# A change to a kernel

A Trainium2 kernel in raw Bass. Each change is traced through the code before it is run; then its result is given, and at the end why.

## The inputs

From the reference program:

~~~python
kernel_name = 'mk_perceiver_d1_seqx_r4_239a18'
~~~

The reference program's inputs, by name, type and shape:

~~~text
x: float32 [16, 64, 1024]
ctx_4096: float32 [16, 1024, 1024]
L0_xattn_x1_scale: float32 [1]
L0_xattn_x1_zp: float32 [1]
L0_xattn_x2_scale: float32 [1]
L0_xattn_x2_zp: float32 [1]
L0_attn_qkv_w: float32 [1024, 3072]
L0_attn_qkv_b: float32 [3072]
L0_attn_out_w: float32 [1024, 1024]
L0_attn_out_b: float32 [1024]
L0_ffn_W: float32 [1024, 1024]
L0_ffn_bias: float32 [1024]
L0_ffn_A: float32 [16, 16, 1024]
L0_ffn_Bf: float32 [16, 1024, 16]
L0_ffn_coeffs: float32 [16]
L0_ffn_scales: float32 [16]
~~~

## The kernel

This version passes the check below. Parts that the changes do not touch are left out, as marked.

~~~python
from contextlib import ExitStack
import numpy as np
import concourse.bass as bass
from concourse import mybir
P = 128
BATCH, SEQ, DM = 16, 64, 1024
CTX = 1024
HEADS, DH = 32, 32
HALF = DH // 2
PAIRS = BATCH // 2
KC = DM // P
NT = 512
RANK = 256
CHUNKS = 2 * CTX // P
GROUPS = 4
HPG = HEADS // GROUPS
EPS = 1e-5
MASK_SEL, MASK_VAL = 51.0, -1304.0
QMAX = 255.0
QMID = 128.0
XSC, WSC, CSC = 64.0, 64.0, 16.0
CODE_BASE = 1024.0
CODE_PAIR = 9.473556003354462e+21
RAW, RING = 2, 6
# ... lines 25 to 30 stand in the diff
ACT = mybir.ActivationFunctionType
AX = mybir.AxisListType
C_ID, C_COS, C_SIN, C_SCAL, C_END = 0, 128, 160, 192, 196
H_ID, H_SEL, H_MASK, H_END = 0, 128, 256, 320
def build(nc, x, ctx_in, consts, consts16, scal, qkv_w, out_w, bias_rows, out_bias, ffn_wt, ffn_bias, lora_a, lora_b, lora_w, out):
    x_pair = x.rearrange("(i b) t d -> i (b t) d", b=2)
    out_pair = out.rearrange("(i b) t d -> i (b t) d", b=2)
    ctx_v = ctx_in.rearrange("(i b) (c p) n -> i b c p n", b=2, p=P)
    x2_dram = nc.dram_tensor("x2_scratch", (PAIRS, P, DM), F32, kind="Internal").ap()
    es = ExitStack()
    with es:
        def sb(name, shape, dt):
            return es.enter_context(nc.sbuf_tensor(name, shape, dt))
        def sem(name):
            return es.enter_context(nc.semaphore(name))
        wq = sb("wq", [P, 2, KC, 3 * DM], F16)
        wo = sb("wo", [P, 2, KC, DM], F16)
        wq_h, wq_l = wq[:, 0, :, :], wq[:, 1, :, :]
        wo_h, wo_l = wo[:, 0, :, :], wo[:, 1, :, :]
        xa = sb("xa", [P, DM], F32)
        xb = sb("xb", [P, DM], F32)
        lnt = sb("lnt", [P, DM], F32)
        q1t = sb("q1t", [P, KC, 2, 2, SEQ], F16)
        xn_h = sb("xn_h", [P, KC, P], F16)
        xn_l = sb("xn_l", [P, KC, P], F16)
        raw = sb("raw", [P, RAW, DM], F32)
        code = sb("code", [P, RING, DM], F16)
        rope = sb("rope", [P, 4, NT], F32)
        at = sb("at", [P, 5 * DM], F32)
        cst = sb("cst", [P, C_END], F32)
        c16 = sb("c16", [P, H_END], F16)
        bias_t = sb("bias_t", [P, 2, NT], F16)
# ... lines 63 to 70 left out
        qc = sb("qc", [P, 6], F32)
# ... lines 72 to 87 left out
        uses = [len(range(n, CHUNKS, 3)) for n in range(3)]
# ... lines 89 to 92 left out
        cosb = cst[:, C_COS:C_COS + DH].unsqueeze(1).to_broadcast([P, NT // DH, DH])
        sin_lo = cst[:, C_SIN:C_SIN + HALF].unsqueeze(1).to_broadcast([P, NT // DH, HALF])
        sin_hi = cst[:, C_SIN + HALF:C_SIN + DH].unsqueeze(1).to_broadcast([P, NT // DH, HALF])
        ident16 = c16[:, H_ID:H_ID + P]
        row_of = c16[:, H_SEL:H_SEL + P]
        mask_rows = c16[:, H_MASK:H_MASK + SEQ].unsqueeze(1).to_broadcast([P, HPG, SEQ])
# ... lines 99 to 108 left out
        wt_early = raw[:, :, :].rearrange("p r (h n) -> p (r h) n", n=NT)
# ... lines 110 to 119 left out
        D = [es.enter_context(nc.psum_tensor(f"dense{n}", [P, NT], F32)) for n in range(2)]
        T = [es.enter_context(nc.psum_tensor(f"turn{n}", [P, NT], F32)) for n in range(2)]
        S = [es.enter_context(nc.psum_tensor(f"score{n}", [P, NT], F32)) for n in range(2)]
        XX = es.enter_context(nc.psum_tensor("cross", [P, 2 * NT], F32))
        X = [XX[:, n * NT:(n + 1) * NT] for n in range(2)]
        s_scal = sem("s_scal")
        s_cst = sem("s_cst")
        s_c16 = sem("s_c16")
        s_ones = sem("s_ones")
        s_orow = sem("s_orow")
        s_ospread = sem("s_ospread")
        s_outb = sem("s_outb")
        s_brow = sem("s_brow")
        s_bset = sem("s_bset")
        s_bhi = sem("s_bhi")
        s_blo = sem("s_blo")
        s_x0 = sem("s_x0")
        s_x = sem("s_x")
        s_x1 = sem("s_x1")
        s_xs = sem("s_xs")
        s_slot = [sem(f"s_slot{n}") for n in range(3)]
        s_ctx0 = [sem(f"s_ctx0_{n}") for n in range(CHUNKS)]
        s_w = [sem(f"s_w{n}") for n in range(W_ALL)]
        s_fill = sem("s_fill")
        s_whi = sem("s_whi")
        s_wlo = sem("s_wlo")
        s_dv = sem("s_dv")
        s_qc = sem("s_qc")
        s_a = sem("s_a")
        s_xn = sem("s_xn")
        s_xnhalf = sem("s_xnhalf")
        s_at = sem("s_at")
        s_ah = sem("s_ah")
        s_xt = sem("s_xt")
        s_xh = sem("s_xh")
        s_xl = sem("s_xl")
# ... lines 156 to 161 stand in the diff
        s_rt = sem("s_rt")
        s_qr = sem("s_qr")
        s_qkt = sem("s_qkt")
        s_qke = sem("s_qke")
        s_v = sem("s_v")
        s_sc = sem("s_sc")
        s_sub = sem("s_sub")
        s_exp = sem("s_exp")
        s_p = sem("s_p")
        s_pt = sem("s_pt")
        s_pte = sem("s_pte")
        s_pv = sem("s_pv")
        s_ch = sem("s_ch")
        s_cl = sem("s_cl")
        s_out = sem("s_out")
        s_o = sem("s_o")
        s_st = sem("s_st")
        s_lora = [sem(f"s_lora{n}") for n in range(4)]
        s_lw = sem("s_lw")
        s_lws = sem("s_lws")
        s_lhi = sem("s_lhi")
        s_llo = sem("s_llo")
        s_wt = [sem(f"s_wt{n}") for n in range(5)]
        s_fb = sem("s_fb")
        s_wf = sem("s_wf")
        s_wsum = sem("s_wsum")
        s_wfh = sem("s_wfh")
        s_wfl = sem("s_wfl")
        s_x2 = [sem(f"s_x2{n}") for n in range(2)]
        s_n3 = sem("s_n3")
# ... lines 192 to 201 left out
        def x_rows(i):
            return xa if isinstance(i, int) and i == 0 else xb
        def above(value):
            return not isinstance(value, int) or value > 0
        qkt_slot = [0, 2, 1, 3]
        def order(i):
            return (0, 1, 2, 3, 4, 5) if isinstance(i, int) and i == 0 else (0, 2, 1, 3, 4, 5)
        def merge_unit(u):
            return u % KC, slice(u // KC * NT, (u // KC + 1) * NT)
        def wt_unit(u):
            k, cols = merge_unit(u)
            if u < 4:
                return wt_early[:, u, :]
            return wt_lnt[:, u - 4, :] if u < 6 else wt[:, k, cols]
# ... lines 216 to 226 left out
        def chunk0_stage(c):
            return o_stage[c] if c < KC else k_stage[c - KC]
# ... lines 229 to 231 left out
            return slots[c if c < 3 else (c - 7) % 3].rearrange("p (a n) -> p a n", a=2)
        def weight_parts(j):
            kc, col = j % KC, j // KC
            both = wq[:, :, kc, col * DM:(col + 1) * DM] if col < 3 else wo[:, :, kc, :]
            return [both[:, n, :].rearrange("p (a n) -> p a n", a=2) for n in range(2)]
        @block.scalar
        def _(act):
            act.dma_start(cst[:, C_SCAL:C_END], scal).then_inc(s_scal, 16)
            act.dma_start(c16[:, :], consts16).then_inc(s_c16, 16)
            act.dma_start(cst[:, 0:C_SCAL], consts).then_inc(s_cst, 16)
            def bias_high():
                act.wait_ge(s_brow, 48)
                act.activation(bias_t[:, :, :].rearrange("p a n -> p (a n)"), bias_stage, ACT.Copy, scale=WSC).then_inc(s_bhi, 1)
            def bias_spread():
                act.wait_ge(s_ospread, 2)
                for n in range(2):
                    act.activation(outb[:, n * NT:(n + 1) * NT], S[n][:, :], ACT.Copy).then_inc(s_outb, 1)
            def weight_hi(j):
                act.wait_ge(s_w[j], 16)
                if 2 * KC <= j < W_QKV:
                    act.wait_ge(s_wlo, j - 2 * KC + 1)
                elif j > W_QKV:
                    act.wait_ge(s_out, 2)
                    act.wait_ge(s_wlo, j)
                act.activation(weight_parts(j)[0], staged(j), ACT.Copy, scale=WSC).then_inc(s_whi, 1)
            def quantise(i, c):
                if isinstance(i, int) and i == 0:
                    src = chunk0_stage(c)
                    act.wait_ge(s_ctx0[c], 16)
                else:
                    n = c % 3
# ... lines 263 to 269 stand in the diff
                if above(taken):
                    act.wait_ge(s_cmm, taken)
                low_bytes = code[:, c % RING, :].bitcast(U8T).rearrange("p (a n b) -> p a n b", a=2, b=2)[:, :, :, 0]
                if isinstance(i, int) and i == 0 and c == CHUNKS - 1:
                    low_bytes, src = low_bytes[:, 0, :], src[:, 0, :]
                act.activation(low_bytes, src, ACT.Identity, scale=qc[:, 1:2], bias=z2).then_inc(s_u8, 1)
            def x_high(i, e):
                act.wait_ge(s_xt, 2 * i + e + 1)
                act.activation(xn_h[:, 4 * e:4 * e + 4, :].rearrange("p k t -> p (k t)"), T[e][:, :],
                               ACT.Copy).then_inc(s_xh, 1)
            def a_high(i, e):
                act.wait_ge(s_at, 2 * i + e + 1)
                act.activation(q1t[:, 4 * e:4 * e + 4, :, 0, :],
                               T[e][:, :].rearrange("p (k b t) -> p k b t", k=4, b=2), ACT.Copy).then_inc(s_ah, 1)
            def qk_evac(i, j):
                act.wait_ge(s_qkt, 4 * i + j + 1)
                if j == 0 and not (isinstance(i, int) and i in (0, PAIRS - 1)):
                    act.wait_ge(s_xs, i + 2)
                act.activation(qkt[:, qkt_slot[order(i)[j]], :], T[j % 2][:, :], ACT.Copy).then_inc(s_qke, 1)
            def v_evac(i, n):
                act.wait_ge(s_qkv, 6 * i + 5 + n)
                act.activation(vv[:, n * NT:(n + 1) * NT], D[n][:, :], ACT.Copy, scale=1.0 / (XSC * WSC)).then_inc(s_v, 1)
            def exponent(i, g):
                act.wait_ge(s_sub, 4 * i + g + 1)
                act.activation(pr[:, g % 2, :], pr[:, g % 2, :], ACT.Exp).then_inc(s_exp, 1)
            def p_evac(i, g):
                act.wait_ge(s_pt, 4 * i + g + 1)
                if above(2 * i + g // 2):
                    act.wait_ge(s_pv, 2 * i + g // 2)
                act.activation(pt[:, g % 2, :], T[g % 2][:, :], ACT.Copy).then_inc(s_pte, 1)
            def c_high(i, half):
                act.wait_ge(s_pv, 2 * i + half + 1)
                ms, cols = slice(4 * half, 4 * half + 4), slice(half * NT // 2, (half + 1) * NT // 2)
                for b in range(2):
                    act.activation(c_h[:, ms, b * SEQ:(b + 1) * SEQ], S[b][:, cols].rearrange("p (m t) -> p m t", t=SEQ),
                                   ACT.Copy, scale=CSC).then_inc(s_ch, 1)
            def c_whole(half):
                act.wait_ge(s_pv, half + 1)
                ms, cols = slice(4 * half, 4 * half + 4), slice(half * NT // 2, (half + 1) * NT // 2)
                for b in range(2):
                    act.activation(c_full[:, ms, b * SEQ:(b + 1) * SEQ], S[b][:, cols].rearrange("p (m t) -> p m t", t=SEQ),
                                   ACT.Copy, scale=CSC * WSC).then_inc(s_cl, 1)
            def lora_high(n):
                act.wait_ge(s_lora[n], 16)
                if n == 0:
                    act.wait_ge(s_cmm, CHUNKS * PAIRS)
# ... lines 316 to 319 left out
            def merged_high(u):
                k, cols = merge_unit(u)
# ... lines 322 to 324 left out
                act.activation(wf_h[:, k, cols], wt_unit(u), ACT.Copy, scale=WSC).then_inc(s_wfh, 1)
# ... lines 326 to 444 left out
            bias_high()
            for c in range(4, 7):
                quantise(0, c)
            bias_spread()
            for c in range(7, CHUNKS):
                quantise(0, c)
            a_high(1, 0)
            a_high(1, 1)
            for j in range(6):
                weight_hi(j)
            x_high(0, 0)
            x_high(0, 1)
            first_pair()
            next_pair(1, True, True)
            with act.Fori(2, PAIRS - 2) as i:
                next_pair(i, True)
            next_pair(PAIRS - 2, False)
            last_pair(PAIRS - 1)
            def y_high(t, s):
                for e in range(2):
                    act.wait_ge(s_yt, 2 * t + e + 1)
                    act.activation(yn_h[s][:, 4 * e:4 * e + 4, :].rearrange("p k t -> p (k t)"), T[e][:, :],
                                   ACT.Copy).then_inc(s_yh, 1)
            y_high(0, 0)
            for u in range(8, 2 * KC):
                merged_high(u)
            y_high(1, 1)
            with act.Fori(1, PAIRS // 2) as j:
                for s in range(2):
                    y_high(2 * j + s, s)
# ... lines 475 to 480 stand in the diff
                n = c % 3
                if isinstance(i, int) and i == 1:
                    if c == 2:
                        sp.wait_ge(s_xt, 2)
                    elif 3 <= c < 7:
                        sp.wait_ge(s_wlo, c + 10)
                    elif 7 <= c < 10:
                        sp.wait_ge(s_u8, CHUNKS + c - 6)
                    elif c >= 10:
                        sp.wait_ge(s_u8, CHUNKS + c - 2)
                    sp.dma_start(chunk1_stage(c), ctx_v[i, c // KC, c % KC, :, :].rearrange("p (a n) -> p a n", a=2)).then_inc(s_ctx0[c], 16)
                    return
                if c == 2:
                    sp.wait_ge(s_xt, 2 * i)
                elif c >= 3:
                    sp.wait_ge(s_u8, CHUNKS * i + c - 2)
                else:
                    sp.wait_ge(s_u8, CHUNKS * i - (0 if c == 0 else 2))
                sp.dma_start(slots[n], ctx_v[i, c // KC, c % KC, :, :]).then_inc(s_slot[n], 16)
            def load_weight(j):
                if KC <= j < 2 * KC:
                    sp.wait_ge(s_u8, j - KC + 1)
                elif j == 2 * KC:
                    sp.wait_ge(s_at, 4)
                elif 2 * KC + 4 <= j < W_QKV:
                    sp.wait_ge(s_wlo, j - 11)
                elif W_QKV <= j < W_QKV + 3:
                    sp.wait_ge(s_wlo, j - 2)
                elif W_QKV + 3 <= j < W_ALL - 1:
                    sp.wait_ge(s_u8, j - 7)
# ... lines 511 to 515 left out
            def store_x2(i):
                sp.wait_ge(s_o, 2 * (i + 1))
                sp.dma_start(x2_dram[i, :, :], xa[:, :]).then_inc(s_st, 16)
# ... lines 519 to 522 left out
            for c in range(4, CHUNKS):
# ... lines 524 to 532 left out
            for c in range(12, CHUNKS):
# ... lines 534 to 538 left out
            def next_set(i, more):
# ... lines 540 to 542 left out
                for c in range(5, CHUNKS):
# ... lines 544 to 550 left out
            sp.wait_ge(s_u8, CHUNKS * PAIRS)
            wt_v = ffn_wt.rearrange("(k p) n -> p k n", p=P)
            def load_wt(n):
                ks = (slice(0, 4), slice(4, 6), slice(6, 8), slice(0, 4), slice(4, 8))[n]
                cols = slice(0, NT) if n < 3 else slice(NT, DM)
                sp.dma_start((wt_early, wt_lnt)[n] if n < 2 else wt[:, ks, cols], wt_v[:, ks, cols]).then_inc(s_wt[n], 16)
# ... lines 557 to 559 left out
            sp.wait_ge(s_cmm, CHUNKS * PAIRS)
# ... lines 561 to 578 left out
            def store(t, s):
                for n in range(2):
                    sp.wait_ge(s_res, 2 * t + n + 1)
                    cols = slice(n * NT, (n + 1) * NT)
                    sp.dma_start(out_pair[t, :, cols], yo[s][:, cols]).then_inc(s_end[s], 16)
# ... lines 584 to 593 left out
        def _(pool):
# ... lines 595 to 613 left out
        def _(dve):
            links = {"base": 0, "n": 0}
            def link(ins):
                links["n"] += 1
                ins.then_inc(s_dv, 1)
                dve.wait_ge(s_dv, links["base"] + links["n"])
            def mean_rstd(src, scale, mv=mv, nw=nw):
                dve.bn_stats(st[:, 0, :], src[:, 0:NT])
                link(dve.bn_stats(st[:, 1, :], src[:, NT:DM]))
                dve.memset(nw[:, 3:4], 0.0)
                link(dve.bn_aggr(mv[:, :], st[:, :, :].rearrange("p a b -> p (a b)")))
                h, y, t = nw[:, 1:2], nw[:, 0:1], nw[:, 2:3]
                link(dve.tensor_scalar(h, mv[:, 1:2], EPS, 0.5 / (scale * scale), ALU.add, ALU.mult))
                link(dve.tensor_scalar(t.bitcast(I32), h.bitcast(I32), 1, None, ALU.logical_shift_right))
                link(dve.tensor_scalar(y.bitcast(I32), t.bitcast(I32), -1.0, float(NEG_RSQRT_MAGIC), ALU.mult, ALU.add))
                for n in range(3):
                    link(dve.tensor_scalar(t, h, y, y, ALU.mult, ALU.mult))
                    link(dve.scalar_tensor_tensor(y, t, 1.5, y, ALU.subtract, ALU.mult))
            def row_stats(i, src):
                if isinstance(i, int) and i == 0:
                    dve.wait_ge(s_x0, 16)
                elif isinstance(i, int) and i == 1:
                    dve.wait_ge(s_x1, 16)
                else:
                    dve.wait_ge(s_x, 16 * (i - 1))
                mean_rstd(src, 1.0)
                a, b = ab[:, 0:1], ab[:, 1:2]
                link(dve.tensor_scalar(a, nw[:, 0:1], qc[:, 0:1], None, ALU.mult))
                link(dve.scalar_tensor_tensor(b, mv[:, 0:1], a, z1, ALU.mult, ALU.subtract))
            def row_codes(i, src):
                link(dve.tensor_scalar(q8_tile, src, ab[:, 0:1], ab[:, 1:2], ALU.mult, ALU.subtract))
                if above(i):
                    dve.wait_ge(s_at, 2 * i)
                dve.tensor_scalar(d16, q8_tile, QMID, None, ALU.subtract, ALU.add, accum_out=rs1[:, :]).then_inc(s_a, 1)
                dve.wait_ge(s_a, i + 1)
                link(dve.tensor_scalar(rs1[:, :], rs1[:, :], qc[:, 3:4], qc[:, 4:5], ALU.mult, ALU.add))
            def out_base(i):
                if isinstance(i, int) and i == 0:
                    dve.wait_ge(s_outb, 2)
                    dve.wait_ge(s_xn, 1)
                else:
                    dve.wait_ge(s_st, 16 * i)
                dve.tensor_tensor(xa[:, :], x_rows(i)[:, :], outb[:, :], ALU.add).then_inc(s_cp, 1)
            def x_shift(i):
                if isinstance(i, int) and i == 0:
                    src = lnt[:, :]
                elif isinstance(i, int) and i == 1:
                    src = xb[:, :]
                else:
                    dve.wait_ge(s_cp, i)
                    src = x_early
                dve.tensor_scalar(x_rows(i)[:, :], src, rs1[:, :], None, ALU.add).then_inc(s_xs, 1)
# ... lines 666 to 672 stand in the diff
            def norm2(i):
                dve.wait_ge(s_ce, 2 * i + 2)
                mean_rstd(x_rows(i)[:, :], XSC)
                if isinstance(i, int) and i == 0:
                    dve.tensor_scalar(lnt[:, 0:NT], x_rows(i)[:, 0:NT], mv[:, 0:1], nw[:, 0:1], ALU.subtract, ALU.mult).then_inc(s_xnhalf, 1)
                    dve.tensor_scalar(lnt[:, NT:DM], x_rows(i)[:, NT:DM], mv[:, 0:1], nw[:, 0:1], ALU.subtract, ALU.mult).then_inc(s_xn, 1)
                else:
                    dve.tensor_scalar(lnt[:, :], x_rows(i)[:, :], mv[:, 0:1], nw[:, 0:1], ALU.subtract, ALU.mult).then_inc(s_xn, 1)
            def x_low(i, e):
                dve.wait_ge(s_xh, 2 * i + e + 1)
                dve.tensor_tensor(xn_l[:, 4 * e:4 * e + 4, :].rearrange("p k t -> p (k t)"), T[e][:, :],
                                  xn_h[:, 4 * e:4 * e + 4, :].rearrange("p k t -> p (k t)"), ALU.subtract).then_inc(s_xl, 1)
            def weight_lo(j):
                dve.wait_ge(s_whi, j + 1)
                hi, lo = weight_parts(j)
                dve.scalar_tensor_tensor(lo, staged(j), WSC, hi, ALU.mult, ALU.subtract).then_inc(s_wlo, 1)
            def cross_evac(i, b):
                dve.wait_ge(s_cmm, CHUNKS * i + 8 * (b + 1))
# ... lines 691 to 696 stand in the diff
                    dve.wait_ge(s_qr, 4 * i + j)
                src = D[j % 2][:, :].rearrange("p (h d) -> p h d", d=DH)
                t1 = rope[:, 0, :].rearrange("p (h d) -> p h d", d=DH)
                t2 = rope[:, 1, :].rearrange("p (h d) -> p h d", d=DH)
                dve.tensor_tensor(t1, src, cosb, ALU.mult)
                dve.tensor_tensor(t2[:, :, 0:HALF], src[:, :, HALF:DH], sin_lo, ALU.mult)
                dve.tensor_tensor(t2[:, :, HALF:DH], src[:, :, 0:HALF], sin_hi, ALU.mult).then_inc(s_rt, 1)
                dve.wait_ge(s_rt, 4 * i + j + 1)
                if above(4 * i + j - 1):
                    dve.wait_ge(s_qkt, 4 * i + j - 1)
                dve.tensor_tensor(rope[:, 2 + j % 2, :], rope[:, 0, :], rope[:, 1, :], ALU.add).then_inc(s_qr, 1)
            def softmax_in(i, g):
                p3 = pr[:, g % 2, :].rearrange("p (h k) -> p h k", k=SEQ)
                s3 = S[g % 2][:, :].rearrange("p (h k) -> p h k", k=SEQ)
                dve.wait_ge(s_sc, 4 * i + g + 1)
                link(dve.tensor_reduce(smx[:, g % 2, :], s3, AX.X, ALU.max))
                if above(4 * i + g - 1):
                    dve.wait_ge(s_pt, 4 * i + g - 1)
                dve.tensor_tensor(p3, s3, smx[:, g % 2, :].unsqueeze(2).to_broadcast([P, HPG, SEQ]),
                                  ALU.subtract).then_inc(s_sub, 1)
            def softmax_out(i, g):
                p3 = pr[:, g % 2, :].rearrange("p (h k) -> p h k", k=SEQ)
                dve.wait_ge(s_exp, 4 * i + g + 1)
                link(dve.tensor_reduce(ssum[:, g % 2, :], p3, AX.X, ALU.add))
                link(dve.reciprocal(ssum[:, g % 2, :], ssum[:, g % 2, :]))
                dve.tensor_tensor(p3, p3, ssum[:, g % 2, :].unsqueeze(2).to_broadcast([P, HPG, SEQ]),
                                  ALU.mult).then_inc(s_p, 1)
            def c_low(i, half):
                ms, cols = slice(4 * half, 4 * half + 4), slice(half * NT // 2, (half + 1) * NT // 2)
                for b in range(2):
                    dve.wait_ge(s_ch, 4 * i + 2 * half + b - 3)
                    tokens = slice(b * SEQ, (b + 1) * SEQ)
                    dve.scalar_tensor_tensor(c_l[:, ms, tokens], S[b][:, cols].rearrange("p (m t) -> p m t", t=SEQ), CSC,
                                             c_h[:, ms, tokens], ALU.mult, ALU.subtract).then_inc(s_cl, 1)
            def out_evac(i, n):
                dve.wait_ge(s_out, 2 * i + n + 1)
                dve.wait_ge(s_cp, i + 1)
                dst = xa[:, n * NT:(n + 1) * NT]
                dve.scalar_tensor_tensor(dst, D[n][:, :], 1.0 / (CSC * WSC), dst, ALU.mult, ALU.add).then_inc(s_o, 1)
            def merged_sum(u):
# ... lines 737 to 739 left out
                dve.scalar_tensor_tensor(wt_unit(u), X[u % 2][:, :], 1.0 / (WSC * WSC), wt_unit(u), ALU.mult, ALU.add).then_inc(s_wsum, 1)
            def merged_low(u):
                k, cols = merge_unit(u)
                dve.wait_ge(s_wfh, u + 1)
                dve.scalar_tensor_tensor(wf_l[:, k, cols], wt_unit(u), WSC, wf_h[:, k, cols],
                                         ALU.mult, ALU.subtract).then_inc(s_wfl, 1)
# ... lines 746 to 750 left out
            def lora_weights():
                dve.wait_ge(s_lw, 16)
                dve.scalar_tensor_tensor(lw[:, :, 0:1], lw[:, :, 0:1], WSC, lw[:, :, 1:2], ALU.mult, ALU.mult).then_inc(s_lws, 1)
                dve.wait_ge(s_lws, 1)
            def lora_low(n):
                dve.wait_ge(s_lhi, n + 1)
                hi, lo = lora_parts(n)
                dve.scalar_tensor_tensor(lo, lora_stage[n], WSC if n < 2 else lw[:, n - 2, 0:1], hi, ALU.mult, ALU.subtract).then_inc(s_llo, 1)
            def first_pair():
# ... lines 760 to 776 left out
                cross_evac(1, 0)
# ... lines 778 to 781 left out
                cross_evac(1, 1)
# ... lines 783 to 788 left out
            def next_pair(i, more, late=False):
# ... lines 790 to 809 left out
                cross_evac(i + 1, 0)
# ... lines 811 to 818 left out
                cross_evac(i + 1, 1)
# ... lines 820 to 847 left out
                merged_sum(5)
                c_low(i, 0)
                for u in range(4):
                    merged_low(u)
                c_low(i, 1)
            link(dve.memset(pick[:, :, :], 0.0))
            for j in range(3):
                dve.memset(pick[32 * j:32 * j + 2, j, :], XSC)
            def bias_low():
                dve.wait_ge(s_bhi, 1)
                dve.scalar_tensor_tensor(bias_low_stage, bias_stage, WSC,
                                         bias_t[:, :, :].rearrange("p a n -> p (a n)"), ALU.mult, ALU.subtract).then_inc(s_bset, 1)
            dve.memset(q1t[:, :, :, 1, :], 1.0).then_inc(s_ones, 1)
            dve.wait_ge(s_scal, 16)
            link(dve.reciprocal(qc[:, 0:1], s1))
            link(dve.reciprocal(qc[:, 1:2], s2))
            link(dve.tensor_tensor(qc[:, 2:3], s1, s2, ALU.mult))
            link(dve.tensor_scalar(qc[:, 3:4], z2, -1.0, -CODE_BASE, ALU.mult, ALU.add))
            link(dve.tensor_tensor(qc[:, 3:4], qc[:, 3:4], qc[:, 2:3], ALU.mult))
            link(dve.tensor_scalar(qc[:, 5:6], z1, -1.0, QMID, ALU.mult, ALU.add))
            link(dve.tensor_scalar(qc[:, 4:5], qc[:, 3:4], qc[:, 5:6], float(CTX), ALU.mult, ALU.mult))
            dve.tensor_tensor(qc[SEQ:P, 2:3], qc[SEQ:P, 2:3], qc[SEQ:P, 5:6], ALU.mult).then_inc(s_qc, 1)
            dve.wait_ge(s_qc, 1)
            q8_tile = rope[:, 0, :].bitcast(U8T)[:, 0:DM]
            row_stats(0, lnt[:, :])
            row_codes(0, lnt[:, :])
            x_shift(0)
            row_stats(1, xb[:, :])
            row_codes(1, xb[:, :])
            bias_low()
# ... lines 878 to 884 stand in the diff
            x_low(0, 1)
            per_pair = 2 * STATS_LINKS + 4 + 2 + 3 * GROUPS
            def run(i):
                links["base"], links["n"] = start + per_pair * (i - 2), 0
                next_pair(i, True)
                assert links["n"] == per_pair, links["n"]
            first_pair()
            next_pair(1, True, True)
            start = links["n"]
            with dve.Fori(2, PAIRS - 2) as i:
                run(i)
            links["base"], links["n"] = start + per_pair * (PAIRS - 4), 0
            next_pair(PAIRS - 2, False)
            last_pair(PAIRS - 1)
            def stats3(s, k):
                dve.wait_ge(s_x2[s], 16 * (k + 1))
                mean_rstd(xs[s], XSC, mv3[s], nw3[s])
            def apply3(t, s):
                if isinstance(t, int) and t == 0:
                    dve.wait_ge(s_xt, 2 * PAIRS)
                    dve.wait_ge(s_wfl, 6)
                else:
                    dve.wait_ge(s_yt, 2 * t)
                dve.tensor_scalar(lnt[:, :], xs[s], mv3[s][:, 0:1], nw3[s][:, 0:1], ALU.subtract, ALU.mult).then_inc(s_n3, 1)
            def residual(t, s, k):
                dve.wait_ge(s_fb, 16)
                dve.wait_ge(s_cp, PAIRS)
                if above(32 * k):
                    dve.wait_ge(s_end[s], 32 * k)
                dve.tensor_tensor(yo[s], xs[s], fbias, ALU.add).then_inc(s_y0, 1)
# ... lines 915 to 920 left out
            def y_evac(t, s, n):
# ... lines 922 to 924 left out
                cols = slice(n * NT, (n + 1) * NT)
                dve.scalar_tensor_tensor(yo[s][:, cols], D[n][:, :], 1.0 / (XSC * WSC), yo[s][:, cols],
                                         ALU.mult, ALU.add).then_inc(s_res, 1)
# ... lines 928 to 978 left out
        def _(pe):
            def turn(bank, src, e, done):
                for k in range(4):
                    c = (4 * e + k) * P
                    ins = pe.transpose(bank[:, k * P:(k + 1) * P], src[:, c:c + P], ident)
                ins.then_inc(done, 1)
            def dense(bank, a_h, a_l, w_h, w_l, col, started, done, between={}, due=None, last=None):
                for k in range(KC):
                    if due:
                        due(k)
                    w_hi, w_lo = w_h[:, k, col:col + NT], w_l[:, k, col:col + NT]
                    pe.matmul(bank[:, :], a_h[:, k, :], w_hi, start=(k == 0 and not started), stop=False)
                    pe.matmul(bank[:, :], a_h[:, k, :], w_lo, start=False, stop=False)
                    ins = pe.matmul(bank[:, :], a_l[:, k, :], w_hi, start=False, stop=(k == KC - 1 and not last))
                    if k == KC - 1:
                        if last:
                            last()
                        else:
                            ins.then_inc(done, 1)
                    for step in between.get(k, ()):
                        step()
            def bias(n, begins):
                rows = slice(32 * (n % 3), 32 * (n % 3) + 32)
                return pe.matmul(D[begins][:, :], pick[rows, n % 3, 0:1].to_broadcast([32, P]), bias_t[rows, n // 3, :],
                                 start=bool(begins), stop=not begins)
            def first_bias(b, n):
                pe.matmul(D[b][:, :], pick[:, n % 3, 0:1].to_broadcast([P, P]), bias_t[:, n // 3, :], start=True, stop=False)
            def two_biases(i, j):
                bias(order(i)[j], 0).then_inc(s_qkv, 1)
                bias(order(i)[j + 1], 1)
            def chunk(i, c):
                b, kc = c // KC, c % KC
                if c == 0:
                    pe.wait_ge(s_ah, 2 * (i + 1))
                    if above(4 * i):
                        pe.wait_ge(s_ce, 2 * i)
# ... lines 1015 to 1024 stand in the diff
            def a_turn(i, e):
                for k in range(4):
                    c = (4 * e + k) * P
                    ins = pe.matmul(T[e][:, k * P:(k + 1) * P], d16[:, c:c + P], ident16, start=True, stop=True)
                ins.then_inc(s_at, 1)
            def qk_turn(i, j):
                pe.wait_ge(s_qr, 4 * i + j + 1)
                turn(T[j % 2], rope[:, 2 + j % 2, :], 0, s_qkt)
            def tiles_due(start):
                return lambda n: pe.wait_ge(s_wlo, start + n + 1)
            def qkv(i, j, between={}, due=None):
                n = order(i)[j]
                if j == 0 and above(2 * i - 1):
                    pe.wait_ge(s_o, 2 * i - 1)
                elif j in (2, 4):
                    pe.wait_ge(s_rt, 4 * i + j - 1)
                def both_biases():
                    if j == 0:
                        if above(2 * i):
                            pe.wait_ge(s_o, 2 * i)
                    else:
                        pe.wait_ge(s_rt, 4 * i + j)
                    two_biases(i, j)
                dense(D[j % 2], xn_h, xn_l, wq_h, wq_l, n * NT, j % 2 == 1, s_qkv, between, due, both_biases if j % 2 == 0 else None)
            def next_codes(i):
                pe.wait_ge(s_a, i + 1)
                for e in range(2):
                    a_turn(i, e)
            def scores(i, half):
                done = 3 + half if isinstance(i, int) and i == 0 else 2 * half + 2
# ... lines 1055 to 1061 left out
                for n in range(2):
                    rows = slice(n * SEQ, (n + 1) * SEQ)
                    pe.matmul(S[n][:, :], row_of[rows, :], mask_rows[rows, :, :], start=True, stop=False)
                for m in range(4):
                    for b in range(2):
                        c, col = m * P + b * SEQ, (2 * m + b) * SEQ
                        for g in range(GROUPS):
                            n, par = g // 2, g % 2
                            rows = slice(32 * g, 32 * g + 32)
                            ins = pe.matmul(S[n][par * SEQ:(par + 1) * SEQ, col:col + SEQ], qkt[rows, 2 * half, c:c + SEQ],
                                            qkt[rows, 2 * half + 1, c:c + SEQ], start=False, stop=(m == 3 and b == 1))
                            if m == 3 and b == 1 and par:
                                ins.then_inc(s_sc, 1)
# ... lines 1075 to 1084 left out
            def values(i, half):
                for m in range(4 * half, 4 * half + 4):
                    for b in range(2):
                        rows = slice(b * SEQ, (b + 1) * SEQ)
                        for g in range(GROUPS):
                            h, c = 4 * m + g, m % 4 * P + g % 2 * SEQ
                            ins = pe.matmul(S[b][32 * g:32 * g + 32, m * SEQ:(m + 1) * SEQ], vv[rows, h * DH:(h + 1) * DH],
                                            pt[rows, g // 2, c:c + SEQ], start=True, stop=True)
                ins.then_inc(s_pv, 1)
            def project(i, n, half, between={}):
                if half == 0:
                    pe.wait_ge(s_v, 2 * i + n + 1)
                if n == 0:
                    pe.wait_ge(s_cl, 4 * i + 2 * half + 2)
                    if isinstance(i, int) and i == 1:
                        pe.wait_ge(s_wlo, W_QKV + 4 * half + 4)
                cols = slice(n * NT, (n + 1) * NT)
                for k in range(4 * half, 4 * half + 4):
                    pe.matmul(D[n][:, :], c_h[:, k, :], wo_h[:, k, cols], start=(k == 0), stop=False)
                    pe.matmul(D[n][:, :], c_h[:, k, :], wo_l[:, k, cols], start=False, stop=False)
                    ins = pe.matmul(D[n][:, :], c_l[:, k, :], wo_h[:, k, cols], start=False, stop=(k == KC - 1))
                    if k == KC - 1:
                        ins.then_inc(s_out, 1)
                    for step in between.get(k, ()):
                        step()
            def project_whole(n, half, between={}):
# ... lines 1111 to 1114 left out
                for k in range(4 * half, 4 * half + 4):
                    if n == 0:
                        pe.wait_ge(s_w[W_QKV + k], 16)
                    ins = pe.matmul(D[n][:, :], c_full[:, k, :], staged(W_QKV + k)[:, n, :], start=(k == 0), stop=(k == KC - 1))
                    if k == KC - 1:
                        ins.then_inc(s_out, 1)
# ... lines 1121 to 1135 left out
            def merge(u):
                k, cols = merge_unit(u)
                if u == 0:
                    pe.wait_ge(s_llo, 4)
                    pe.wait_ge(s_ce, 2 * PAIRS)
                if u >= 2:
                    pe.wait_ge(s_wsum, u - 1)
                rank_rows = slice(k * P, (k + 1) * P)
                for j in range(2):
                    pe.matmul(X[u % 2][:, :], la[j][0][:, rank_rows], lb[j][0][:, cols], start=(j == 0), stop=False)
                    pe.matmul(X[u % 2][:, :], la[j][0][:, rank_rows], lb[j][1][:, cols], start=False, stop=False)
                    ins = pe.matmul(X[u % 2][:, :], la[j][1][:, rank_rows], lb[j][0][:, cols], start=False, stop=(j == 1))
                ins.then_inc(s_wf, 1)
            def y_turn(t):
                pe.wait_ge(s_n3, t + 1)
                for e in range(2):
                    if isinstance(t, int) and t == 0:
# ... lines 1153 to 1166 left out
            def high(j, ks, rows, due=None, between={}):
                n = order(0)[j]
                for k in ks:
                    if due:
                        due(k)
                    for a in rows:
                        pe.matmul(D[j % 2][:, :], a[:, k, :], wq_h[:, k, n * NT:(n + 1) * NT], start=False, stop=False)
                    for step in between.get(k, ()):
                        step()
            def low(j, due=None, between={}):
                n = order(0)[j]
                for k in range(KC):
                    if due:
                        due(k)
                    ins = pe.matmul(D[j % 2][:, :], xn_h[:, k, :], wq_l[:, k, n * NT:(n + 1) * NT], start=False, stop=(k == KC - 1))
                    if k == KC - 1:
                        ins.then_inc(s_qkv, 1)
# ... lines 1184 to 1187 left out
            def bias_to_rows():
                pe.wait_ge(s_cst, 16)
                pe.wait_ge(s_orow, 16)
                for n in range(2):
                    pe.matmul(S[n][:, :], ident[0:1, 0:1].to_broadcast([1, P]), outb[0:1, n * NT:(n + 1) * NT],
# ... lines 1193 to 1236 left out
                def codes_turned(e):
                    if ahead:
                        pe.wait_ge(s_ah, 2 * i + 3 + e)
                pe.wait_ge(s_xl, 2 * i + 2)
                qkv(i, 0, {5: [at(next_codes, i + 1)]} if ahead else {})
                qkv(i, 1, {0: [at(c, 0)], 2: [at(c, 1)], 4: [at(codes_turned, 0), at(qk_turn, i, 0)], 5: [at(c, 2), at(m, 0)], 7: [at(c, 3)]})
                qkv(i, 2, {1: [at(c, 4)], 3: [at(codes_turned, 1), at(qk_turn, i, 1)], 4: [at(c, 5), at(m, 1)], 6: [at(scores, i, 0)], 7: [at(c, 6)]})
                qkv(i, 3, {1: [at(c, 7)], 2: [at(m, 2)], 5: [at(turned, i, 0), at(qk_turn, i, 2)], 6: [at(turned, i, 2), at(p_turn, i, 0)], 7: [at(p_turn, i, 1)]})
                qkv(i, 4, {1: [at(m, 3)], 4: [at(evacuated, i, 1), at(qk_turn, i, 3)], 6: [at(c, 8)], 7: [at(c, 9)]})
                qkv(i, 5, {0: [at(scores, i, 1)], 1: [at(c, 10, 11), at(m, 4)], 2: [at(c, 12, 13), at(m, 5)], 3: [at(c, 14, 15), at(values_due, i, 0)], 4: [at(values, i, 0)],
                           6: [at(evacuated, i, 0), at(p_turn, i, 2)], 7: [at(p_turn, i, 3)]})
                project(i, 0, 0, {2: [at(values_due, i, 1)], 3: [at(values, i, 1)]})
                project(i, 1, 0)
                if ahead:
                    x_turn(i + 1)
                else:
                    merge(6)
                    merge(7)
                project(i, 0, 1)
                project(i, 1, 1)
            pe.wait_ge(s_c16, 16)
            next_codes(0)
            pe.wait_ge(s_ones, 1)
            for n in range(4):
                chunk(0, n)
            bias_to_rows()
            for n in range(4, CHUNKS):
                chunk(0, n)
            pe.wait_ge(s_ah, 2)
            next_codes(1)
# ... lines 1267 to 1272 stand in the diff
            with pe.Fori(2, PAIRS - 1) as i:
                next_pair(i, True)
            next_pair(PAIRS - 1, False)
            y_turn(0)
            for u in range(8, 12):
                merge(u)
            def merged_due(n):
                return lambda k: pe.wait_ge(s_wfl, KC * n + k + 1)
            def ffn(t, s, n, first=False):
                if n == 0:
                    pe.wait_ge(s_yl, 2 * t + 2)
                if first:
                    pe.wait_ge(s_o, 2 * PAIRS - 1 + n)
                else:
                    pe.wait_ge(s_res, 2 * t - 1 + n)
                between = {k: [at(merge, 12 + k)] for k in range(4)} if first and n == 0 else {}
                if first and n == 1:
                    between = {3: [at(y_turn, 1)]}
                dense(D[n], yn_h[s], yn_l[s], wf_h, wf_l, n * NT, False, s_ffn, between, merged_due(n) if first else None)
            def two(j, first, last):
                for s in range(2):
                    t = 2 * j + s
                    ffn(t, s, 0, first and s == 0)
                    if (s == 0 or not last) and not (first and s == 0):
                        y_turn(t + 1)
                    ffn(t, s, 1, first and s == 0)
            two(0, True, False)
            with pe.Fori(1, PAIRS // 2 - 1) as j:
                two(j, False, False)
            two(PAIRS // 2 - 1, False, True)
def _constants():
    t = np.arange(P) % SEQ
# ... lines 1305 to 1309 left out
def _constants16():
    t = np.arange(P)
    hidden = np.arange(SEQ)[None, :] > (t % SEQ)[:, None]
    mask = np.where(hidden, MASK_VAL, 0.0)
    row_of = np.where(t[:, None] % SEQ == t[None, :] % SEQ, MASK_SEL, 0.0)
    return np.concatenate([np.eye(P), row_of, mask], axis=1).astype(np.float16)
def kernel(**inputs):
# ... lines 1317 to 1321 left out
    rows = a["L0_attn_qkv_b"].reshape(2, 3, NT).transpose(1, 0, 2).reshape(3, 1, 2 * NT)
    arrays = {
# ... lines 1324 to 1330 left out
        "bias_rows": f(np.broadcast_to(rows, (3, 2, 2 * NT)).reshape(6, 2 * NT)),
# ... lines 1332 to 1341 left out
    result = nc.dram_tensor("result", (BATCH, SEQ, DM), F32, kind="ExternalOutput").ap()
# ... lines 1343 to 1345 left out
~~~

## The check

Each version is built for the chip and then run in the instruction-level simulator with its race detector on. The run must end, and the outputs must be finite and agree with the reference within bounds. A version can fail by a data race, a semaphore race, a deadlock, NaN or inf, wrong values, a read of memory that it has not written, or a refusal by the build. The simulator fills memory that was never written with NaN and refuses most reads of bytes that still belong to an earlier tile.

## Change 1, to the kernel above

~~~diff
--- before.py
+++ after.py
@@ -25,6 +25,7 @@
 NEG_RSQRT_MAGIC = 0x5F3759DF - (1 << 22) - (1 << 31)
 W_QKV, W_ALL = 24, 32
 STATS_LINKS = 11
+WARM = 40
 F32, F16 = mybir.dt.float32, mybir.dt.float16
 I32, U8T = mybir.dt.int32, mybir.dt.uint8
 ALU = mybir.AluOpType
@@ -156,6 +157,7 @@
         s_u8 = sem("s_u8")
         s_u8half = sem("s_u8half")
         s_cmm = sem("s_cmm")
+        s_cbank = sem("s_cbank")
         s_ce = sem("s_ce")
         s_cp = sem("s_cp")
         s_qkv = sem("s_qkv")
@@ -263,7 +265,7 @@
                     src = slots[n].rearrange("p (a n) -> p a n", a=2)
                     if isinstance(i, int) and i == 1:
                         src = chunk1_stage(c)
-                        act.wait_ge(s_ctx0[c], 32)
+                        act.wait_ge(s_ctx0[c], 48 if c == CHUNKS - 1 else 32)
                     else:
                         act.wait_ge(s_slot[n], 16 * (uses[n] * (i - 2) + c // 3 + 1))
                 taken = CHUNKS * i + c - (CHUNKS % RING - 1 if c < CHUNKS % RING else RING - 1)
@@ -475,6 +477,10 @@
         @block.sync
         def _(sp):
             def load_chunk(i, c):
+                if isinstance(i, int) and i == 0 and c == CHUNKS - 1:
+                    for n in range(2):
+                        sp.dma_start(chunk0_stage(c)[:, n, :], ctx_v[0, c // KC, c % KC, :, n * NT:(n + 1) * NT]).then_inc(s_ctx0[c], 16)
+                    return
                 if isinstance(i, int) and i == 0:
                     sp.dma_start(chunk0_stage(c), ctx_v[0, c // KC, c % KC, :, :].rearrange("p (a n) -> p a n", a=2)).then_inc(s_ctx0[c], 16)
                     return
@@ -666,7 +672,7 @@
                 dve.wait_ge(s_xs, i + 1)
             def last_codes():
                 c = CHUNKS - 1
-                dve.wait_ge(s_ctx0[c], 16)
+                dve.wait_ge(s_ctx0[c], 32)
                 dve.wait_ge(s_cmm, c - RING + 1)
                 low_bytes = code[:, c % RING, :].bitcast(U8T).rearrange("p (a n b) -> p a n b", a=2, b=2)[:, 1, :, 0]
                 dve.tensor_scalar(low_bytes, chunk0_stage(c)[:, 1, :], qc[:, 1:2], z2, ALU.mult, ALU.add).then_inc(s_u8half, 1)
@@ -691,6 +697,19 @@
                 rows = slice(b * SEQ, (b + 1) * SEQ)
                 link(dve.scalar_tensor_tensor(x_rows(i)[rows, :], XX[0:SEQ, :], qc[0:SEQ, 2:3], x_rows(i)[rows, :], ALU.mult, ALU.add))
                 dve.scalar_tensor_tensor(x_rows(i)[rows, :], XX[SEQ:P, :], qc[SEQ:P, 2:3], x_rows(i)[rows, :], ALU.mult, ALU.add).then_inc(s_ce, 1)
+            def cross_evac_last():
+                rows = slice(SEQ, P)
+                for n in range(2):
+                    cols = slice(n * NT, (n + 1) * NT)
+                    dve.wait_ge(s_cmm, CHUNKS - 1 + n)
+                    if n == 0:
+                        dve.wait_ge(s_cbank, 1)
+                    link(dve.scalar_tensor_tensor(xa[rows, cols], XX[0:SEQ, cols], qc[0:SEQ, 2:3], xa[rows, cols], ALU.mult, ALU.add))
+                    ins = dve.scalar_tensor_tensor(xa[rows, cols], XX[SEQ:P, cols], qc[SEQ:P, 2:3], xa[rows, cols], ALU.mult, ALU.add)
+                    if n == 0:
+                        link(ins)
+                    else:
+                        ins.then_inc(s_ce, 1)
             def rotate(i, j):
                 dve.wait_ge(s_qkv, 6 * i + j + 1)
                 if above(4 * i + j):
@@ -878,7 +897,7 @@
             x_shift(1)
             cross_evac(0, 0)
             last_codes()
-            cross_evac(0, 1)
+            cross_evac_last()
             norm2(0)
             weight_lo(0)
             x_low(0, 0)
@@ -1015,10 +1034,11 @@
                 if c == KC:
                     pe.wait_ge(s_ce, 2 * i + 1)
                 pe.wait_ge(s_u8, CHUNKS * i + c + 1)
-                if isinstance(i, int) and i == 0 and c == CHUNKS - 1:
-                    pe.wait_ge(s_u8half, 1)
                 lhs = q1t[:, kc, b, :, :].rearrange("p h t -> p (h t)")
                 for n in range(2):
+                    if n and isinstance(i, int) and i == 0 and c == CHUNKS - 1:
+                        ins.then_inc(s_cbank, 1)
+                        pe.wait_ge(s_u8half, 1)
                     ins = pe.matmul(X[n][:, :], lhs, code[:, c % RING, n * NT:(n + 1) * NT],
                                     start=(kc == 0), stop=(kc == KC - 1))
                 ins.then_inc(s_cmm, 1)
@@ -1267,6 +1287,8 @@
             pe.wait_ge(s_blo, 48)
             started(0)
             started(1)
+            for _ in range(WARM):
+                pe.matmul(S[0][:, 0:SEQ + P], row_of, c16[:, H_SEL:H_END], start=True, stop=True)
             x_turn(0, first=True)
             first_pair()
             next_pair(1, True)
~~~

### Trace

1. The diff, hunk by hunk.
   - `WARM = 40`, a Python constant.
   - `s_cbank`, one more semaphore.
   - `quantise(1, 15)` waits for 48 instead of 32 on `s_ctx0[15]`.
   - `load_chunk(0, 15)` becomes two DMAs of `[P, NT]`, each adding 16 to `s_ctx0[15]`.
   - `last_codes` waits for 32 on `s_ctx0[15]`.
   - A new `cross_evac_last` on the Vector engine works on `xa[64:128]`, `XX` by bank, `qc`, `s_cmm`, `s_cbank`, `s_ce` and `s_dv`.
   - Its call replaces `cross_evac(0, 1)`.
   - `chunk(0, 15)` moves the `s_u8half` wait between the two matmuls and adds the `s_cbank` increment.
   - Forty matmuls write `S[0][:, 0:192]` before `x_turn(0)`.

2. Warm matmuls, shapes. The weights are `row_of`, `[128, 128]` fp16. The moving operand is `c16[:, 128:320]`, 192 columns, and the output is `SEQ + P = 192` fp32 columns, 768 bytes of one 2 KiB bank. `c16` is loaded before `pe.wait_ge(s_c16, 16)`. The operands are legal.

3. Warm matmuls, ordering. Could ScalarE still be reading `S[0]`? `bias_to_rows` wrote it, and `bias_spread` reads it on ScalarE, between `quantise(0, 6)` and `quantise(0, 7)`. TensorE has since passed `chunk(0, 7)`, which waits for `s_u8 >= 8`. That increment comes from an ACTIVATE behind `bias_spread` on ScalarE's FIFO queue, so the reads are done. Later score matmuls open with `start=True` on the same engine, so the leftover products are overwritten and the bits cleared. This place holds.

4. `chunk(0, 15)` on TensorE. It waits for `s_u8 >= 16`, met by ScalarE's half `low_bytes[:, 0, :]`, bytes of code columns 0 to 511. The n=0 matmul reads columns 0:512, only that half. At n=1, `ins` is the n=0 matmul, so `ins.then_inc(s_cbank, 1)` attaches to an engine instruction. Then `s_u8half >= 1` guards columns 512:1024, written by `last_codes` on the Vector engine. After the loop `s_cmm` becomes 16. The producing halves match the consuming matmuls.

5. `cross_evac_last`, n=0: it waits for `s_cmm >= 15`, then `s_cbank >= 1`. The n=0 matmul is the last write to bank `X[0]`, and matmuls complete in order. The Vector engine reads `XX[0:64, 0:512]` and `XX[64:128, 0:512]`, bank 0, while TensorE may write bank 1. Does the PSUM collision rule bite? The Trainium skill's PSUM page puts the conflict at bank × quadrant, so different banks are clean. n=1 waits for `s_cmm >= 16`, after the bank 1 matmul. The two updates of `xa[64:128, cols]` per half are separated by `link`. The last adds 1 to `s_ce`, making 2 as before. `chunk(1, 0)` waits for `s_ce >= 2`, so bank 0 is not reused early.

6. Is there a deadlock? On the Vector engine `last_codes` precedes `cross_evac_last`, so `s_u8half` does not depend on the evacuation. TensorE's bank 0 matmul does not need it either. No cycle appears.

7. Operands and link counts. The instruction has one PSUM tensor, a pointer scalar `qc[0:SEQ]` and one SBUF tensor `xa[64:128]`; there is one SBUF tensor input, so the two-tensor quadrant hazard on the VectorE page does not arise. The old call made one link, the new one makes three: two at n=0, one at n=1. They are outside the hardware loop, and `start = links["n"]` is taken after `next_pair(1, True, True)`, so the base moves by 2 and `per_pair` is unaffected.

8. `s_ctx0[15]` for pair 1. The totals are 16 + 16 from pair 0 and 16 from pair 1, so the wait for 48 is met only when all three are complete. Is the third ordered behind the first two? `load_chunk(1, 15)` waits for `s_u8 >= 16 + 13 = 29`. `quantise(1, 12)` waits for `s_cmm >= 16 + 12 - 5 = 23`, hence for `chunk(0, 15)`, hence for `s_u8half`, hence for the Vector engine's wait for 32. The third is ordered.

9. `s_ctx0[15]` for pair 0. The new writers are
   `for n in range(2): sp.dma_start(chunk0_stage(c)[:, n, :], ...).then_inc(s_ctx0[c], 16)`, with no wait between them. The readers are `last_codes`, now with `dve.wait_ge(s_ctx0[c], 32)`, and ScalarE's `quantise(0, 15)`. In the latter, the branch for `i == 0` still says `act.wait_ge(s_ctx0[c], 16)`, with `src[:, 0, :]` as its source. The intention is that 16 means the n=0 half has landed. Does it?

10. Both DMAs are in flight together from the SP queue. Each DMA brings its 16 as increments of 1 from up to 16 engines, plus immediate ones where fewer are used. With 128 partitions all 16 engines take part. A value of 16 can be, say, 10 from the first DMA and 6 from the second. The Trainium skill's DMA page describes precisely this: two DMAs in flight sharing one semaphore let a wait on the first pass before it has landed, and completion is not FIFO per issuing engine. It reports stale partitions seen on trn2 and asks for one semaphore per in-flight slot.

11. Could another wait close it? ScalarE's other wait before reading is `act.wait_ge(s_cmm, taken)` with `taken = 15 - 5 = 10`, which comes from `chunk(0, 9)` and says nothing about staging for chunk 15. `quantise(0, 14)` waits on `s_ctx0[14]`, another semaphore. The Vector engine's wait for 32 is not signalled to ScalarE before this read. The suspicion stands: the wait for 16 can be met by increments of either DMA, and `src[:, 0, :]` can be read while the first DMA still writes it.

12. Do other printed uses share a semaphore the same way? `s_brow` is waited for at 48. In `store`, two DMAs share `s_end[s]`, but the wait is for `32 * k`, the full sum. Those waits take complete totals; the value 16 in step 9 is a partial total, so they lend it no support.

13. Weighing. The TensorE, PSUM and link changes hold. The fault is the partial wait on a semaphore raised by two unordered DMAs. It is present in the structure on every schedule, although stale bytes depend on timing. The same line also leaves the SBUF read unordered with the first DMA's write, but the cause is the ambiguous semaphore wait, so a semaphore race is forecast ahead of a data race.

Verdict before the run: it fails with a semaphore race (chance of passing: 8 in 100).

### Result

The version failed with a semaphore race.

~~~text
SemaphoreRace: Activation (I-106) waits for semaphore $133 s_ctx0_15 >= 16, which can be met by SP (I-839) (incremented it to 16) and also by SP (I-840) (incremented it to 32): on hardware the wait may pass after either.
~~~

## Trying a fix

Steps 9 to 11 found it: I-839 and I-840 are the two half DMAs of `load_chunk(0, 15)`, and I-106 is `quantise(0, 15)`. Each half needs its own semaphore; that keeps the early start which a wait for 32 would lose. No other printed wait shows the slip.

~~~diff
--- before.py
+++ after.py
@@ -141,4 +141,5 @@
         s_slot = [sem(f"s_slot{n}") for n in range(3)]
         s_ctx0 = [sem(f"s_ctx0_{n}") for n in range(CHUNKS)]
+        s_ctx0half = sem("s_ctx0half")
         s_w = [sem(f"s_w{n}") for n in range(W_ALL)]
         s_fill = sem("s_fill")
@@ -266,5 +267,5 @@
                     if isinstance(i, int) and i == 1:
                         src = chunk1_stage(c)
-                        act.wait_ge(s_ctx0[c], 48 if c == CHUNKS - 1 else 32)
+                        act.wait_ge(s_ctx0[c], 32)
                     else:
                         act.wait_ge(s_slot[n], 16 * (uses[n] * (i - 2) + c // 3 + 1))
@@ -480,5 +481,5 @@
                 if isinstance(i, int) and i == 0 and c == CHUNKS - 1:
                     for n in range(2):
-                        sp.dma_start(chunk0_stage(c)[:, n, :], ctx_v[0, c // KC, c % KC, :, n * NT:(n + 1) * NT]).then_inc(s_ctx0[c], 16)
+                        sp.dma_start(chunk0_stage(c)[:, n, :], ctx_v[0, c // KC, c % KC, :, n * NT:(n + 1) * NT]).then_inc(s_ctx0half if n else s_ctx0[c], 16)
                     return
                 if isinstance(i, int) and i == 0:
@@ -673,5 +674,5 @@
             def last_codes():
                 c = CHUNKS - 1
-                dve.wait_ge(s_ctx0[c], 32)
+                dve.wait_ge(s_ctx0half, 16)
                 dve.wait_ge(s_cmm, c - RING + 1)
                 low_bytes = code[:, c % RING, :].bitcast(U8T).rearrange("p (a n b) -> p a n b", a=2, b=2)[:, 1, :, 0]
~~~

ScalarE's 16 can now come only from the first half and the Vector engine's 16 only from the second, each matching the half it reads. Pair 1 brings `s_ctx0[15]` to 32, and its DMA follows both reads through `s_u8`, `s_cmm` and `s_u8half`. One more semaphore is used, and the printed names leave room for it. The remaining risk is a second fault in left-out lines that the first one hid. Chance of passing: 90 in 100.

The patched version passed the check.

The run confirms the patched version in the simulator; it was not run on a chip. It cures the fault: each reader waits for the full 16 of its own half, with no wait added, and neither the split nor the early start is given up. It costs one semaphore. That there was room also rested on left-out lines, likely 192 to 201; the build accepted it. Separate semaphores were not the only mend: raising the wait in `quantise(0, 15)` to 32 would also remove the fault, but ScalarE would then wait for both halves.

## Why change 1 failed

The deciding rule is in the message and on the Trainium skill's DMA page: of two DMAs in flight on one semaphore, only the full sum says which bytes have landed. Before the change one DMA filled the whole stage and 16 was its full count, so the same wait was sound. That page reports stale partitions on trn2, so a chip can be harmed too; this kernel's case there is not run.

The trace in hindsight. Steps 9 to 11 decided it, and they hold. Recounted: 31 - 2 = 29 for `load_chunk(1, 15)`, 28 - 5 = 23 for `quantise(1, 12)`, and three links against one. Step 12 rested on left-out lines for `s_brow`, whose DMAs are not printed. The patched version keeps `cross_evac_last`, `s_cbank` and the warm loop of 40 matmuls, so its pass supports steps 3 to 7 in the simulator and settles nothing about the chip. The unordered SBUF read that step 13 attached to the same wait goes away with the repair.

To carry over. When one DMA is split into two that raise the same semaphore and can be in flight together, check every wait on it, in each engine and each branch: a wait for less than the full total does not say which half landed. Waits raised to the new total do not cover the reader that keeps the old value.
